# A change to a kernel

A Trainium2 kernel in raw Bass. Each change is traced through the code before it is run; then its result is given, and at the end why.

## The inputs

The reference program's inputs, by name, type and shape:

~~~text
x: float32 [4, 512, 512]
ctx_512: float32 [4, 512, 128]
L0_xattn_W_k: float32 [128, 128]
L0_xattn_b_k: float32 [128]
L0_xattn_ln_gamma: float32 [512]
L0_xattn_ln_beta: float32 [512]
L0_ffn_router_w: float32 [16, 512]
L0_ffn_e_bias: float32 [16]
L0_ffn_gate_up_proj: float32 [16, 384, 512]
L0_ffn_down_proj: float32 [16, 512, 192]
L0_ffn_shared_gate_w: float32 [192, 512]
L0_ffn_shared_up_w: float32 [192, 512]
L0_ffn_shared_down_w: float32 [512, 192]
L1_xattn_Wq: float32 [512, 512]
L1_xattn_Wkv_expand: float32 [1024, 128]
L1_xattn_Wout: float32 [512, 512]
L1_ffn_W1: float32 [2048, 512]
L1_ffn_W2: float32 [512, 2048]
~~~

## The kernel

This version passes the check below. Parts that the changes do not touch are left out, as marked.

~~~python
from contextlib import ExitStack
import numpy as np
import concourse.bass as bass
from concourse import mybir
ACT = mybir.ActivationFunctionType
ALU = mybir.AluOpType
F32 = mybir.dt.float32
F16 = mybir.dt.float16
I16 = mybir.dt.int16
I32 = mybir.dt.int32
U32 = mybir.dt.uint32
AX = mybir.AxisListType
P = 128
B, S, H = 4, 512, 512
T = B * S
NT = T // P
TB = S // P
# ... lines 18 to 21 left out
NH, HD = 16, 32
HG = P // HD
NG = NH // HG
QT = T * TOPK // P + E
XS, WS, HS, QS = 2048.0, 256.0, 16.0, 16.0
# ... lines 27 to 34 left out
class Scope:
    def __init__(self, nc, stage):
        self.nc, self.stage, self.stack, self.made = nc, stage, ExitStack(), []
    def __enter__(self):
        return self
    def __exit__(self, *e):
        if self.made and e[0] is None:
            with self.nc.Block() as block:
                @block.sync
                def _(sp):
                    for sem in self.made:
                        sp.sem_clear(sem)
        return self.stack.__exit__(*e)
    def sb(self, name, shape, dt=F32):
        return self.stack.enter_context(self.nc.sbuf_tensor(f"{self.stage}_{name}", shape, dt))
    def ps(self, name, shape, dt=F32):
        return self.stack.enter_context(self.nc.psum_tensor(f"{self.stage}_{name}", shape, dt))
    def sems(self, names):
        made = [self.stack.enter_context(self.nc.semaphore(f"{self.stage}_{n}")) for n in names.split()]
        self.made += made
        return made
# ... lines 56 to 59 left out
def attention0(nc, d, W, logits, ident):
    with Scope(nc, "a0") as s:
# ... lines 62 to 121 left out
        with s.block() as block:
# ... lines 123 to 167 left out
            def _(act):
                with act.Fori(0, B) as b:
                    def split_hi(c):
                        e, (at, n, hi, lo), k = chunk_of(b, c)
                        act.wait_ge(w_in[k], b * (PERB // 2) * 16 + (c // 2) * 16 + 16)
                        act.activation(W[:, bass.ds(e, 1), hi:hi + n].rearrange("p a n -> p (a n)"),
                                       stage[:, k, 0:n], ACT.Copy, scale=WS).then_inc(w_hi, 1)
# ... lines 175 to 258 left out
            def _(dve):
# ... lines 260 to 262 left out
                with dve.Fori(0, B // 2) as bb:
                    for j in range(2):
                        b = bb * 2 + j
                        def split_lo(c):
# ... lines 267 to 269 left out
                            nc.vector.scalar_tensor_tensor(
                                W[rows, bass.ds(e, 1), lo:lo + n].rearrange("p a n -> p (a n)"), stage[rows, k, 0:n], WS,
# ... lines 272 to 344 left out
def routing(nc, d, W, logits, route):
    slots, weights, tokens, experts = route
    NQ = NT + QT
    with Scope(nc, "rt") as s:
# ... lines 349 to 357 left out
        before = s.sb("before", [P, P])
# ... lines 359 to 384 left out
        (bias_in, made, setup, ex_done, step, m_done, rank_done, count_done, w_hi, w_lo) = s.sems(
            "bias_in made setup ex_done step m_done rank_done count_done w_hi w_lo")
# ... lines 387 to 391 left out
        with s.block() as block:
# ... lines 393 to 400 left out
            def _(pool):
                pool.iota(iota[:], pattern=[[1, P]], base=0, channel_multiplier=0, allow_small_or_imprecise_dtypes=True).then_inc(setup, 1)
                pool.iota(tokid[:], pattern=[[P, NT]], base=0, channel_multiplier=1, allow_small_or_imprecise_dtypes=True).then_inc(setup, 1)
                pool.memset(ones[:], 1.0).then_inc(made, 1)
                pool.wait_ge(made, 1)
                pool.affine_select(out=before[:], in_=ones[:], compare_op=ALU.is_gt, fill=0.0, base=0,
                                   pattern=[[1, P]], channel_multiplier=-1).then_inc(setup, 1)
                pool.memset(carry[:, 0], 0.0).then_inc(setup, 1)
                pool.memset(scan[:], 0.0).then_inc(setup, 1)
            @block.scalar
            def _(act):
                act.activation(ex[:], logits[:], ACT.Exp, scale=-1.0).then_inc(ex_done, 1)
                for c, (at, n, hi, lo) in enumerate(CHUNKS):
                    act.wait_ge(w_in[c % 2], 16 * (c // 2) + 16)
                    act.activation(W[:, E, hi:hi + n], stage[:, c % 2, 0:n], ACT.Copy, scale=WS).then_inc(w_hi, 1)
            @block.tensor
            def _(pe):
                pe.wait_ge(setup, 5)
# ... lines 419 to 434 left out
            def _(dve):
# ... lines 436 to 455 left out
                dve.wait_ge(setup, 5)
# ... lines 457 to 503 left out
                for c, (at, n, hi, lo) in enumerate(CHUNKS):
                    dve.wait_ge(w_hi, c + 1)
                    rows = slice(64, P) if hi == lo else slice(0, P)
                    v.scalar_tensor_tensor(W[rows, E, lo:lo + n], stage[rows, c % 2, 0:n], WS, W[rows, E, hi:hi + n],
# ... lines 508 to 512 left out
def experts_ffn(nc, d, W, route, ident16):
    slots, weights, tokens, experts = route
    NQ = NT + QT
    with Scope(nc, "ex") as s:
# ... lines 517 to 536 left out
        def at(i, q):
            return i + q // 2, q % 2
        with s.block() as block:
# ... lines 540 to 601 left out
            def _(act):
# ... lines 603 to 606 left out
                def gate(i, j):
                    act.wait_ge(gu_done[j], i + 1)
                    act.wait_ge(h_done[j], i)
                    act.activation(silu[:, j], gu_ps[j][:, 0:EI], ACT.Silu, scale=1.0 / (XS * WS)).then_inc(silu_done[j], 1)
                def copy_y(i, j):
                    act.wait_ge(y_done[j], i + 1)
                    act.wait_ge(y_out[j], i * 16)
                    act.activation(y[:, j], y_ps[j][:], ACT.Copy, scale=1.0 / (HS * WS)).then_inc(y_copied[j], 1)
# ... lines 615 to 626 left out
            def _(dve):
                v = nc.vector
                def inner(i, j):
                    dve.wait_ge(silu_done[j], i + 1)
                    v.scalar_tensor_tensor(h[:, j], gu_ps[j][:, EI:2 * EI], HS / (XS * WS), silu[:, j],
# ... lines 632 to 662 left out
def at(i, q):
    return i + q // 2, q % 2
# ... lines 665 to 680 left out
def combine(nc, d, route, xnT, L, ident16):
    slots, weights, tokens, experts = route
    CH = L_N // (NT // 2)
    with Scope(nc, "co") as s:
# ... lines 685 to 701 left out
        with s.block() as block:
# ... lines 703 to 743 left out
                gather(*at(0, 0))
                with pool.Fori(0, NT // 2 - 1) as i:
                    for q in (0, 1):
                        gather(*at(i, q + 1))
                        power(*at(i, q))
                gather(*at(0, NT - 1))
                power(*at(0, NT - 2))
                power(*at(0, NT - 1))
            @block.scalar
            def _(act):
                with act.Fori(0, NT // 2) as i:
                    act.wait_ge(w_in, 16 * i + 16)
                    act.activation(L[:, 0, bass.ds(i * CH, CH)], stage[:], ACT.Copy, scale=WS).then_inc(w_hi, 1)
                    for j in range(2):
                        act.wait_ge(xn_set[j], i + 1)
                        act.wait_ge(tr_done[j], i)
                        act.activation(pair[:, j, 0:H], xn[:, j], ACT.Copy, scale=XS).then_inc(hi_set[j], 1)
                        act.wait_ge(tr_done[j], i + 1)
                        act.activation(xnT[:, :, :, bass.ds((i * 2 + j) * P, P)].rearrange("p s k n -> p (s k) n"),
                                       tr_ps[j][:], ACT.Copy).then_inc(tr_copied[j], 1)
            @block.tensor
            def _(pe):
                with pe.Fori(0, NT // 2) as i:
                    for j in range(2):
                        pe.wait_ge(lo_set[j], i + 1)
                        pe.wait_ge(tr_copied[j], i)
                        for k in range(2 * KC):
                            last = pe.transpose(tr_ps[j][:, k], pair[:, j, k * P:(k + 1) * P], ident16[:])
                        last.then_inc(tr_done[j], 1)
            @block.vector
            def _(dve):
                v = nc.vector
                with dve.Fori(0, NT // 2) as i:
                    for j in range(2):
                        dve.wait_ge(x_in[j], 32 * i + 32)
                        n = TOPK + 1
                        v.tensor_tensor(xa[:, j], xa[:, j], xb[:, j], ALU.add).then_inc(acc[j], 1)
                        dve.wait_ge(gathered[j], 16 * TOPK * (i + 1))
                        for k in range(TOPK):
                            dve.wait_ge(acc[j], i * n + k + 1)
                            v.scalar_tensor_tensor(xa[:, j], yk[:, j, k], weights[:, bass.ds(i * 2 + j, 1), k], xa[:, j],
                                                   ALU.mult, ALU.add).then_inc(acc[j], 1)
                        normalise_tile(nc, dve, acc[j], i * n + n, xa[:, j], j, i, c, (stat, aggr, var_set, rstd_set, xn_set, mhalf_set), xn[:, j])
                        dve.wait_ge(hi_set[j], i + 1)
                        v.scalar_tensor_tensor(pair[:, j, H:2 * H], xn[:, j], XS, pair[:, j, 0:H], ALU.mult,
                                               ALU.subtract).then_inc(lo_set[j], 1)
                    dve.wait_ge(w_hi, i + 1)
                    v.scalar_tensor_tensor(L[:, 1, bass.ds(i * CH, CH)], stage[:], WS, L[:, 0, bass.ds(i * CH, CH)],
                                           ALU.mult, ALU.subtract).then_inc(w_lo, 1)
NEG = -60000.0
BIGI = 16384.0
AS = 64.0
def attention1(nc, d, xnT, L, W1, AT):
    U = B * NG
    CH = W1_N // U
    SCALE = 1.0 / (QS * QS * float(np.sqrt(HD)))
    with Scope(nc, "a1") as s:
        qk = s.sb("qk", [P, 2, 4, S], F16)
        NS = 4
        stk = s.sb("stk", [3 * HD + 1, NS, 2, HG, S], F16)
        vv = s.sb("vv", [P, 2, TB, P])
        pT = s.sb("pT", [P, 2, HG, S])
        rec = s.sb("rec", [P, S])
        o = s.sb("o", [P, S])
        mx = s.sb("mx", [P, 2, HG * TB])
        m16 = s.sb("m16", [P, HG * TB], F16)
        mT = s.sb("mT", [HG * TB, P], F16)
        ones = s.sb("ones", [P, HD])
        zero = s.sb("zero", [P, P], F16)
        bigI = s.sb("bigI", [P, P], F16)
        ident = s.sb("ident", [P, P], F16)
        hide = s.sb("hide", [P, P], F16)
        hideT = s.sb("hideT", [P, P], F16)
        stage = s.sb("stage", [P, CH])
        a_ps = s.ps("a_ps", [P, S])
        k_ps = s.ps("k_ps", [P, S])
        s_ps = [s.ps(f"s_ps{r}", [P, S]) for r in range(2)]
        sT_ps = [s.ps(f"sT_ps{r}", [P, S]) for r in range(2)]
        o_ps = s.ps("o_ps", [P, S])
        sum_ps = s.ps("sum_ps", [P, S])
# ... lines 824 to 832 stand in the diff
        NST = 3 * HG
        def slot(i, j):
            return (i % (NS // 2)) * 2 + j
        with s.block() as block:
            @block.gpsimd
            def _(pool):
                pool.memset(ones[:], 1.0).then_inc(setup, 1)
                pool.memset(zero[:], 0.0).then_inc(made, 1)
                pool.wait_ge(made, 1)
                def select(out, op, fill, base=0, cm=1, step=-1):
                    pool.affine_select(out=out, in_=zero[:], compare_op=op, fill=fill, base=base, pattern=[[step, P]],
                                       channel_multiplier=cm).then_inc(setup, 1)
                select(bigI[:], ALU.not_equal, BIGI)
# ... lines 846 to 851 stand in the diff
                    made = nc.snap(i * 2 + j + 1)
                    sp.wait_ge(ql, made)
                    sp.wait_ge(kl, made)
                    for h in range(HG):
                        r = slice(h * HD, (h + 1) * HD)
                        for part, which in enumerate((slice(0, 3, 2), slice(1, 3), slice(0, 4, 3))):
                            sp.dma_start(stk[part * HD:(part + 1) * HD, bass.ds(slot(i, j), 1), :, h]
                                         .rearrange("p a w n -> p (a w) n"), qk[r, j, which]).then_inc(stacked[j], 16)
                def max_row(i, j):
                    sp.wait_ge(mT_copied, i * 2 + j + 1)
                    sp.dma_start(stk[3 * HD:3 * HD + 1, bass.ds(slot(i, j), 1), 0].rearrange("p a h (t n) -> p (a h t) n", t=TB),
                                 mT[:]).then_inc(mrow_in, 16)
                def load(u):
                    sp.wait_ge(w_lo, u)
                    sp.dma_start(stage[:], d["w1"][:, bass.ds(u * CH, CH)]).then_inc(w_in, 16)
                def step(i, q, last=False):
                    load(i * 2 + q)
                    max_row(*at(i, q + 1))
                    if not last:
                        stack(*at(i, q + 3))
                for u in range(3):
                    stack(*at(0, u))
                max_row(*at(0, 0))
                with sp.Fori(0, U // 2 - 2) as i:
                    for q in (0, 1):
                        step(i, q)
                step(U // 2 - 2, 0)
                step(U // 2 - 2, 1, last=True)
                step(U // 2 - 1, 0, last=True)
                load(U - 1)
                sp.wait_ge(mrow_in, 16 * U)
            @block.tensor
            def _(pe):
                def values_of(i, j):
                    w = i * 2 + j
                    pe.wait_ge(kl, w + 1)
                    pe.wait_ge(kh, w + 1)
                    row, col = w // NG * S, w % NG * P
                    for t in range(TB):
                        for n, (x, y) in enumerate(((0, 0), (0, 1), (1, 0))):
                            last = pe.matmul(k_ps[:, t * P:(t + 1) * P], L[:, x, bass.ds(row + L_CTX + t * P, P)],
                                             L[:, y, bass.ds(col + L_WKV + H, P)], start=(n == 0), stop=(n == 2))
                    last.then_inc(v_done, 1)
                def queries_of(i, j, m_of=None):
                    w_ = i * 2 + j
                    col, row = w_ % NG * P, w_ // NG * S
                    pe.wait_ge(ql, w_)
                    n = 0
                    for k in range(KC):
                        for w, x in ((0, 0), (0, 1), (1, 0)):
                            if n == 6 and m_of is not None:
                                maxima(*m_of)
                            last = pe.matmul(a_ps[:], L[:, w, bass.ds(col + L_WQ + k * H, P)], xnT[:, x, k, bass.ds(row, S)],
                                             start=(n == 0), stop=(n == 3 * KC - 1))
                            n += 1
                    last.then_inc(q_done, 1)
                    pe.wait_ge(v_copied, w_)
                    if m_of is not None:
                        pe.wait_ge(mT_copied, m_of[0] * 2 + m_of[1] + 1)
                    for n, (w, x) in enumerate(((0, 0), (0, 1), (1, 0))):
                        last = pe.matmul(k_ps[:], L[:, w, bass.ds(col + L_WKV, P)], L[:, x, bass.ds(row + L_CTX, S)],
                                         start=(n == 0), stop=(n == 2))
                    last.then_inc(k_done, 1)
                def maxima(i, j, values=1):
                    pe.wait_ge(m16_set, i * 2 + j + 1)
                    pe.wait_ge(v_copied, i * 2 + j + 1 + values)
# ... lines 918 to 928 stand in the diff
                        pe.matmul(out[:, 0:(t + 1) * P], stacked_rows(3 * HD, i, j, 0, h, t * P, (t + 1) * P),
# ... lines 930 to 940 stand in the diff
                                  stacked_rows(3 * HD + 1, i, j, 0, h, t * P, S), start=True, stop=True)
                        pe.matmul(out[:, 0:P], bigI[:], hideT[:], start=False, stop=True,
                                  skip_group_check=True).then_inc(sT_done[h % 2], 1)
                def values(i, j, t):
                    u = i * 2 + j
                    for r in range(2):
                        pe.wait_ge(sT_used[r], u * 2 * TB + (t + 1) * 2)
                    if t == 0:
                        pe.wait_ge(o_done, u)
                        pe.wait_ge(v_copied, u + 1)
                    for out, what in ((o_ps, vv), (sum_ps, None)):
                        for h in range(HG):
                            r = slice(h * HD, (h + 1) * HD)
                            lhs = ones[:] if what is None else vv[:, j, t, r]
# ... lines 955 to 974 stand in the diff
                        queries_of(*at(i, q + 3), m_of=at(i, q + 1))
                queries_of(*at(0, 0))
                values_of(*at(0, 0))
                queries_of(*at(0, 1))
                values_of(*at(0, 1))
                queries_of(*at(0, 2))
                for h in range(HG):
                    first_pass(*at(0, 0), h)
# ... lines 983 to 988 stand in the diff
                step(U // 2 - 2, 0)
                step(U // 2 - 2, 1, last=True)
                region(at(0, U - 2), at(0, U - 1))
                pe.wait_ge(mT_copied, U - 1)
                maxima(*at(0, U - 1), values=0)
                region(at(0, U - 1))
            @block.scalar
            def _(act):
                def queries_out(i, j):
                    u = i * 2 + j
                    act.wait_ge(q_done, u + 1)
                    act.wait_ge(stacked[j], i * 16 * NST)
                    act.activation(qk[:, j, 0], a_ps[:], ACT.Copy, scale=QS / (XS * WS)).then_inc(qh, 1)
                    act.wait_ge(k_done, u + 1)
                    act.activation(qk[:, j, 2], k_ps[:], ACT.Copy, scale=QS / (WS * WS)).then_inc(kh, 1)
                def values_out(i, j):
                    act.wait_ge(v_done, i * 2 + j + 1)
                    act.wait_ge(av_done[j], i * TB)
                    act.activation(vv[:, j].rearrange("p t n -> p (t n)"), k_ps[:], ACT.Copy, scale=1.0 / (WS * WS)).then_inc(v_copied, 1)
                def copy_max(i, j):
                    act.wait_ge(mT_done, i * 2 + j + 1)
                    act.wait_ge(mrow_in, 16 * (i * 2 + j))
                    act.activation(mT[:], mT_ps, ACT.Copy).then_inc(mT_copied, 1)
                def exps(i, j):
                    u = i * 2 + j
                    for t in range(TB):
                        if t == 0:
                            act.wait_ge(av_done[1 - j], (i + j) * TB)
                        elif t >= 2:
                            act.wait_ge(av_done[j], i * TB + t - 1)
                        for h in range(HG):
                            act.wait_ge(sT_done[h % 2], u * 2 * TB + t * 2 + h // 2 + 1)
                            act.activation(pT[:, t % 2, h, t * P:S], sT_ps[h % 2][:, 0:S - t * P], ACT.Exp, scale=SCALE)\
                                .then_inc(sT_used[h % 2], 1)
                def output(i, j):
                    u = i * 2 + j
                    act.wait_ge(o_done, u + 1)
                    act.activation(AT[:, 0, bass.ds(u % NG, 1), bass.ds(u // NG * S, S)].rearrange("p a n -> p (a n)"),
                                   o[:], ACT.Copy, scale=AS).then_inc(ah, 1)
                def split(u):
                    act.wait_ge(w_in, 16 * u + 16)
                    act.activation(W1[:, 0, bass.ds(u * CH, CH)], stage[:], ACT.Copy, scale=WS).then_inc(w_hi, 1)
                def step(i, q, last=False):
                    exps(*at(i, q))
                    values_out(*at(i, q + 2))
                    copy_max(*at(i, q + 1))
                    if not last:
                        queries_out(*at(i, q + 3))
                    output(*at(i, q))
                    split(i * 2 + q)
                queries_out(*at(0, 0))
                values_out(*at(0, 0))
                queries_out(*at(0, 1))
                values_out(*at(0, 1))
                queries_out(*at(0, 2))
                copy_max(*at(0, 0))
                with act.Fori(0, U // 2 - 2) as i:
                    for q in (0, 1):
                        step(i, q)
                step(U // 2 - 2, 0)
                step(U // 2 - 2, 1, last=True)
                exps(*at(0, U - 2))
                copy_max(*at(0, U - 1))
                output(*at(0, U - 2))
                split(U - 2)
                exps(*at(0, U - 1))
                output(*at(0, U - 1))
                split(U - 1)
            @block.vector
            def _(dve):
                v = nc.vector
                def project(i, j):
                    u = i * 2 + j
                    dve.wait_ge(qh, u + 1)
                    v.scalar_tensor_tensor(qk[:, j, 1], a_ps[:], QS / (XS * WS), qk[:, j, 0], ALU.mult, ALU.subtract).then_inc(ql, 1)
                    dve.wait_ge(kh, u + 1)
                    v.scalar_tensor_tensor(qk[:, j, 3], k_ps[:], QS / (WS * WS), qk[:, j, 2], ALU.mult, ALU.subtract).then_inc(kl, 1)
                def maxima(i, j):
                    u = i * 2 + j
                    for h in range(HG):
                        for t in range(TB):
                            dve.wait_ge(s_done[t % 2], u * 2 * HG + h * 2 + t // 2 + 1)
                            v.reduce_max(mx[:, j, h * TB + t:h * TB + t + 1], s_ps[t % 2][:, 0:(t + 1) * P], AX.X)\
                                .then_inc(s_used[t % 2], 1)
                    dve.wait_ge(s_used[1], (u + 1) * 2 * HG)
                    dve.wait_ge(s_used[0], (u + 1) * 2 * HG)
                    dve.wait_ge(mT_done, u)
                    v.tensor_scalar(m16[:], mx[:, j], -1.0 / WS, None, ALU.mult).then_inc(m16_set, 1)
                def average(i, j):
                    u = i * 2 + j
                    dve.wait_ge(av_done[j], (i + 1) * TB)
                    v.reciprocal(rec[:], sum_ps[:]).then_inc(rec_done, 1)
                    dve.wait_ge(rec_done, u + 1)
                    dve.wait_ge(ah, u)
                    v.tensor_tensor(o[:], o_ps[:], rec[:], ALU.mult).then_inc(o_done, 1)
                def output(i, j):
                    u = i * 2 + j
                    dve.wait_ge(ah, u + 1)
                    v.scalar_tensor_tensor(AT[:, 1, bass.ds(u % NG, 1), bass.ds(u // NG * S, S)].rearrange("p a n -> p (a n)"),
                                           o[:], AS, AT[:, 0, bass.ds(u % NG, 1), bass.ds(u // NG * S, S)].rearrange("p a n -> p (a n)"),
                                           ALU.mult, ALU.subtract).then_inc(al, 1)
                def split(u):
                    dve.wait_ge(w_hi, u + 1)
                    v.scalar_tensor_tensor(W1[:, 1, bass.ds(u * CH, CH)], stage[:], WS, W1[:, 0, bass.ds(u * CH, CH)],
                                           ALU.mult, ALU.subtract).then_inc(w_lo, 1)
                def step(i, q, last=False):
                    maxima(*at(i, q + 1))
                    average(*at(i, q))
                    if not last:
# ... lines 1098 to 1104 stand in the diff
                with dve.Fori(0, U // 2 - 2) as i:
                    for q in (0, 1):
                        step(i, q)
                step(U // 2 - 2, 0)
                step(U // 2 - 2, 1, last=True)
                step(U // 2 - 1, 0, last=True)
                average(*at(0, U - 1))
                output(*at(0, U - 1))
                split(U - 1)
def project_out(nc, d, xnT, L, W2, AT, x3, ident16):
    CH = W2_N // (NT // 2)
    with Scope(nc, "po") as s:
        xn = s.sb("xn", [P, 2, H])
        pair = s.sb("pair", [P, 2, 2 * H], F16)
        stage = s.sb("stage", [P, CH])
        mhalf = s.sb("mhalf", [P, 1])
        c = {"st": s.sb("st", [P, 2, 6]), "mv": s.sb("mv", [P, 2, 2]), "var": s.sb("var", [P, 2]), "rstd": s.sb("rstd", [P, 2])}
        o_ps = [s.ps(f"o_ps{j}", [P, H]) for j in range(2)]
        tr_ps = [s.ps(f"tr_ps{j}", [P, 2 * KC, P], F16) for j in range(2)]
        def duo(name):
            return s.sems(f"{name}0 {name}1")
        o_done, x3_done, stat, aggr, var_set, rstd_set, xn_set, hi_set, lo_set, tr_done, tr_copied = [
            duo(n) for n in "o_done x3_done stat aggr var_set rstd_set xn_set hi_set lo_set tr_done tr_copied".split()]
        x_in, mhalf_set, w_in, w_hi, w_lo = s.sems("x_in mhalf_set w_in w_hi w_lo")
        with s.block() as block:
            @block.sync
            def _(sp):
                sp.dma_start(x3[:], d["x2"]).then_inc(x_in, 16)
                with sp.Fori(0, NT // 2) as i:
                    sp.wait_ge(w_lo, i)
                    sp.dma_start(stage[:], d["w2"][:, bass.ds(i * CH, CH)]).then_inc(w_in, 16)
            @block.gpsimd
            def _(pool):
                pool.memset(mhalf[:], -0.5).then_inc(mhalf_set, 1)
                pool.wait_ge(mhalf_set, 1)
                with pool.Fori(0, NT // 2) as i:
                    for j in range(2):
                        pool.wait_ge(var_set[j], i + 1)
                        nc.gpsimd.tensor_tensor(c["rstd"][:, j:j + 1], c["var"][:, j:j + 1], mhalf[:], ALU.pow)\
                            .then_inc(rstd_set[j], 1)
            @block.tensor
            def _(pe):
                def out(i, j):
                    pe.wait_ge(x3_done[j], i)
                    n = 0
                    for g in range(NG):
                        for x, w in ((0, 0), (0, 1), (1, 0)):
                            last = pe.matmul(o_ps[j][:], AT[:, x, g, bass.ds((i * 2 + j) * P, P)],
                                             L[:, w, L_WO + g * H:L_WO + (g + 1) * H], start=(n == 0), stop=(n == 3 * NG - 1))
                            n += 1
                    last.then_inc(o_done[j], 1)
                def transposes(i, j):
                    pe.wait_ge(lo_set[j], i + 1)
                    pe.wait_ge(tr_copied[j], i)
                    for k in range(2 * KC):
                        last = pe.transpose(tr_ps[j][:, k], pair[:, j, k * P:(k + 1) * P], ident16[:])
                    last.then_inc(tr_done[j], 1)
                out(*at(0, 0))
                out(*at(0, 1))
                with pe.Fori(0, NT // 2 - 1) as i:
                    for q in (0, 1):
                        out(*at(i, q + 2))
                        transposes(*at(i, q))
                transposes(*at(0, NT - 2))
                transposes(*at(0, NT - 1))
            @block.scalar
            def _(act):
                with act.Fori(0, NT // 2) as i:
                    act.wait_ge(w_in, 16 * i + 16)
                    act.activation(W2[:, 0, bass.ds(i * CH, CH)], stage[:], ACT.Copy, scale=WS).then_inc(w_hi, 1)
                    for j in range(2):
                        act.wait_ge(xn_set[j], i + 1)
                        act.wait_ge(tr_done[j], i)
                        act.activation(pair[:, j, 0:H], xn[:, j], ACT.Copy, scale=XS).then_inc(hi_set[j], 1)
                        act.wait_ge(tr_done[j], i + 1)
                        act.activation(xnT[:, :, :, bass.ds((i * 2 + j) * P, P)].rearrange("p s k n -> p (s k) n"),
                                       tr_ps[j][:], ACT.Copy).then_inc(tr_copied[j], 1)
            @block.vector
            def _(dve):
                v = nc.vector
                dve.wait_ge(x_in, 16)
                with dve.Fori(0, NT // 2) as i:
                    for j in range(2):
                        x = x3[:, bass.ds(i * 2 + j, 1), :].rearrange("p a n -> p (a n)")
                        dve.wait_ge(o_done[j], i + 1)
                        v.scalar_tensor_tensor(x, o_ps[j][:], 1.0 / (AS * WS), x, ALU.mult, ALU.add).then_inc(x3_done[j], 1)
# ... lines 1191 to 1195 left out
                    v.scalar_tensor_tensor(W2[:, 1, bass.ds(i * CH, CH)], stage[:], WS, W2[:, 0, bass.ds(i * CH, CH)],
                                           ALU.mult, ALU.subtract).then_inc(w_lo, 1)
GS = 16.0
def ffn1(nc, d, xnT, W1, W2, x3):
# ... lines 1200 to 1202 left out
    with Scope(nc, "ff") as s:
# ... lines 1204 to 1214 left out
        with s.block() as block:
# ... lines 1216 to 1246 left out
            def _(act):
                with act.Fori(0, B) as b:
                    def scaled(i, j):
# ... lines 1250 to 1252 left out
                        act.activation(hq[:, j], h_ps[j][:], ACT.Copy, scale=10.0 / (XS * WS)).then_inc(hq_done[j], 1)
# ... lines 1254 to 1263 left out
            def _(dve):
                v = nc.vector
                with dve.Fori(0, B) as b:
# ... lines 1267 to 1279 left out
                    for t in range(TB):
                        x = x3[:, bass.ds(b * TB + t, 1), :].rearrange("p a n -> p (a n)")
                        v.scalar_tensor_tensor(x, y_ps[t][:], 1.0 / (GS * WS), x, ALU.mult, ALU.add).then_inc(out_added, 1)
# ... lines 1283 to 1288 left out
def build(nc, d):
# ... lines 1290 to 1293 left out
    with Scope(nc, "k") as s:
# ... lines 1295 to 1297 left out
        (made,) = s.sems("made")
        with Scope(nc, "l0") as l0:
# ... lines 1300 to 1302 left out
            with s.block() as block:
                @block.gpsimd
                def _(pool):
                    pool.memset(ident[:], 0.0).then_inc(made, 1)
                    pool.wait_ge(made, 1)
                    pool.affine_select(out=ident[:], in_=ident[:], compare_op=ALU.not_equal, fill=1.0, base=0,
                                       pattern=[[-1, P]], channel_multiplier=1).then_inc(made, 1)
                    pool.wait_ge(made, 2)
                    nc.gpsimd.tensor_copy(ident16[:], ident[:]).then_inc(made, 1)
                    pool.wait_ge(made, 3)
# ... lines 1313 to 1361 left out
~~~

## The check

Each version is built for the chip and then run in the instruction-level simulator with its race detector on. The run must end, and the outputs must be finite and agree with the reference within bounds. A version can fail by a data race, a semaphore race, a deadlock, NaN or inf, wrong values, a read of memory that it has not written, or a refusal by the build. The simulator fills memory that was never written with NaN and refuses most reads of bytes that still belong to an earlier tile.

## Change 1, to the kernel above

~~~diff
--- before.py
+++ after.py
@@ -824,9 +824,9 @@
         mT_ps = k_ps[0:HG * TB, 0:P // 2].bitcast(F16)
         def duo(name):
             return s.sems(f"{name}0 {name}1")
-        (made, setup, q_done, k_done, v_done, qh, ql, kh, kl, v_copied, mrow_in, m16_set, mT_done, mT_copied,
+        (made, setup, row_set, q_done, k_done, v_done, qh, ql, kh, kl, v_copied, mrow_in, m16_set, mT_done, mT_copied,
          rec_done, o_done, ah, al, w_in, w_hi, w_lo) = s.sems(
-            "made setup q_done k_done v_done qh ql kh kl v_copied mrow_in m16_set mT_done mT_copied "
+            "made setup row_set q_done k_done v_done qh ql kh kl v_copied mrow_in m16_set mT_done mT_copied "
             "rec_done o_done ah al w_in w_hi w_lo")
         s_done, s_used, sT_done, sT_used, av_done, stacked = [
             duo(n) for n in "s_done s_used sT_done sT_used av_done stacked".split()]
@@ -846,6 +846,8 @@
                 select(ident[:], ALU.not_equal, 1.0)
                 select(hide[:], ALU.is_ge, NEG)
                 select(hideT[:], ALU.is_ge, NEG, cm=-1, step=1)
+                pool.wait_ge(setup, 5)
+                pool.memset(stk[3 * HD:3 * HD + 1, :, 1], WS).then_inc(row_set, 1)
             @block.sync
             def _(sp):
                 def stack(i, j):
@@ -918,11 +920,11 @@
                     pe.transpose(mT_ps, m16[:], ident[:]).then_inc(mT_done, 1)
                 def stacked_rows(rows, i, j, which, h, a, b):
                     return stk[0:rows, bass.ds(slot(i, j), 1), which, h, a:b].rearrange("p a n -> p (a n)")
-                def first_pass(i, j, h):
+                def first_pass(i, j, h, ts=range(TB)):
                     u = i * 2 + j
                     if h == 0:
                         pe.wait_ge(stacked[j], (i + 1) * 16 * NST)
-                    for t in range(TB):
+                    for t in ts:
                         n = u * 2 * HG + h * 2 + t // 2
                         pe.wait_ge(s_used[t % 2], n)
                         out = s_ps[t % 2]
@@ -930,11 +932,11 @@
                                   stacked_rows(3 * HD, i, j, 1, h, 0, (t + 1) * P), start=True, stop=True)
                         pe.matmul(out[:, t * P:(t + 1) * P], bigI[:], hide[:], start=False, stop=True,
                                   skip_group_check=True).then_inc(s_done[t % 2], 1)
-                def second_pass(i, j, t):
+                def second_pass(i, j, t, hs):
                     u = i * 2 + j
                     if t == 0:
                         pe.wait_ge(mrow_in, (u + 1) * 16)
-                    for h in range(HG):
+                    for h in hs:
                         pe.wait_ge(sT_used[h % 2], u * 2 * TB + t * 2 + h // 2)
                         out = sT_ps[h % 2]
                         pe.matmul(out[:, 0:S - t * P], stacked_rows(3 * HD + 1, i, j, 1, h, t * P, (t + 1) * P),
@@ -955,20 +957,20 @@
                             last = pe.matmul(out[r, t * P:S], lhs, pT[:, t % 2, h, t * P:S], start=(t == 0),
                                              stop=(t == TB - 1), tile_position=(0, h * HD), skip_group_check=True)
                     last.then_inc(av_done[j], 1)
-                def region(now, nxt=None):
-                    second_pass(*now, 0)
-                    if nxt:
-                        first_pass(*nxt, 0)
-                    for t in range(1, TB):
-                        second_pass(*now, t)
-                        values(*now, t - 1)
-                        if nxt:
-                            first_pass(*nxt, t)
+                def region(now, nxt=None, values_for=None):
+                    for t in range(TB):
+                        for half in range(2):
+                            second_pass(*now, t, (2 * half, 2 * half + 1))
+                            if nxt:
+                                first_pass(*nxt, t, (2 * half, 2 * half + 1))
+                        if t > 0:
+                            values(*now, t - 1)
+                    if values_for:
+                        values_of(*values_for)
                     values(*now, TB - 1)
-                pe.wait_ge(setup, 6)
+                pe.wait_ge(setup, 5)
                 def step(i, q, last=False):
-                    region(at(i, q), at(i, q + 1))
-                    values_of(*at(i, q + 2))
+                    region(at(i, q), at(i, q + 1), values_for=at(i, q + 2))
                     if last:
                         maxima(*at(i, q + 1))
                     else:
@@ -983,6 +985,7 @@
                 pe.wait_ge(kl, 3)
                 maxima(*at(0, 0))
                 pe.wait_ge(mT_copied, 1)
+                pe.wait_ge(row_set, 1)
                 with pe.Fori(0, U // 2 - 2) as i:
                     for q in (0, 1):
                         step(i, q)
@@ -1098,7 +1101,6 @@
                         project(*at(i, q + 3))
                     output(*at(i, q))
                     split(i * 2 + q)
-                v.memset(stk[3 * HD:3 * HD + 1, :, 1], WS).then_inc(setup, 1)
                 for u in range(3):
                     project(*at(0, u))
                 maxima(*at(0, 0))
~~~

### Trace

1. The hunks, in order.
- Semaphores: `row_set` is added to both the tuple and the name string, at the same place.
- gpsimd: `pool.wait_ge(setup, 5)`, then a memset of `stk[96:97, :, 1]` that increments `row_set`.
- `first_pass` gains `ts` and `second_pass` gains `hs`. Banks `s_ps`, `sT_ps`; semaphores `s_used`, `s_done`, `sT_used`, `sT_done`.
- `region` is reordered, and `values_of` (bank `k_ps`, `v_done`) moves ahead of the last `values`. The PE start wait goes from `setup` 6 to 5.
- PE waits for `row_set` 1 before its loop.
- DVE loses the memset with its `setup` increment.

2. Names and counts. Both lists read made, setup, row_set, q_done, so unpacking agrees. `setup` receives ones (1) and the selects bigI, ident, hide, hideT (4), which makes 5, all from gpsimd. The former sixth was the DVE memset. Both waits for 5 can be met, and only by the full set. `row_set` has one increment and one wait. `Scope.__exit__` clears it in a later block, as it is in `self.made`.

3. The new operand. `stk` is [97, 4, 2, 4, 512] F16 in SBUF. The slice `[96:97, :, 1]` is one partition starting at 96, with 4 slots × 4 heads × 512 elements, where the slot step is 4096 elements. That is a partition plus at most three free dims. GpSimd may write SBUF, the dtype is 2 bytes and aligned, and 256.0 is exact in fp16. It touches no PSUM, so the GpSimd restriction does not apply.

4. Is anything reading row 96 of which=1 before the memset? `first_pass` uses `stacked_rows(3 * HD, ...)`, rows 0..95. Only `second_pass` uses 97 rows. Its first call is in `step(0, 0)`, after `pe.wait_ge(row_set, 1)`. The engine-attached increment fires at completion, when the writes have landed. The prologue has only queries, values_of, first_pass and maxima.

5. Does the memset overlap a DMA that used to follow it? The old DVE memset preceded `project(0)`, so every stack DMA came later. Now `stack` may run alongside, but it writes partitions 0..95. `max_row(0)` writes partition 96 in `bass.ds(slot(i, j), 1), 0`, the which=0 half. Per slot, which=0 is elements 0..2047 and which=1 is 2048..4095. The bytes are disjoint, so missing order is harmless. Nobody else writes the which=1 row.

6. Do the split calls cover each tile once, in the consumer's order? `first_pass(*nxt, t, (2*half, 2*half+1))` binds h=t and ts=(0,1), then (2,3). The four trips give h=0..3, each with t=0..3. DVE `maxima` walks h, then t, with `s_done[t % 2] >= u*8 + h*2 + t//2 + 1`, the same order. `second_pass` gives h=(0,1), then (2,3) for each t, matching `exps`. The `stacked` and `mrow_in` waits repeat with the same value. The prologue `first_pass(*at(0, 0), h)` uses the default range(4).

7. Can the new PE order cycle with ACT? Take u=0.
- t=0: h=0,1 need `sT_used` 0; h=2,3 need 1, from exps(0; t=0, h=0,1). That exps waits for `av_done[1] >= 0`.
- t=1: h=0,1 need 2; h=2,3 need 3, from exps t=1, which has no additional wait. Then values(0) needs 2 per semaphore.
- t=2: h=2 needs `sT_used[0] >= 5`, from exps t=2, h=0. That waits for `av_done[0] >= 1`, values(0), already issued at the end of trip 1.
- t=3: h=2 needs 7, whose exps waits for `av_done[0] >= 2`, values(1), issued at the end of trip 2.

At u=5 (i=2, j=1) the bases are 40 for `sT_used` and 8 for `av_done[1]`, with the same shape. At t=0 exps waits for `av_done[0] >= 12`, the final values of unit 4, in the previous region. The last region, u=U-1, has the same waits without a next unit.

8. Can it cycle with DVE? values(u, 0) now stands behind all of first_pass(u+1) for h=0 and h=1. At u=0, h=1, t=3 waits for `s_used[1] >= 8 + 2 + 1 = 11`. That needs DVE maxima(1) to have processed h=0 and h=1, t=1. DVE reaches maxima(1) straight after its prologue project(0..2) and maxima(0), whose PE and ACT sources are all before the loop. At u=5, maxima(6) follows average(4), project(7), output(4), split(4). Those need `av_done[0]` 12, `qh`/`kh` 8, `ah` 5 and `w_hi` 5. They come from PE's step 4, ACT's step 4 and load(4), none from region 5. values(5, 0) waits for `o_done >= 5`, average(4), which precedes maxima(6). The chain only goes backwards in units.

9. Is `k_ps` free when `values_of(u+2)` runs earlier? It waits for `kl >= u+3` and `kh >= u+3`. For u=0 that is 3, supplied by the prologue, so DVE and ACT have read k of unit 2. But the bank also holds `mT_ps`: the prologue `maxima(*at(0, 0))` transposes there after k of unit 2. ACT's read is closed by `pe.wait_ge(mT_copied, 1)` before the loop. For u=5, `queries_of(7, m_of=5)` places maxima(5) ahead, waits for `mT_copied >= 6`, then writes k of unit 7, and `kl >= 8` guards the overwrite. At u=U-3, values_of(U-1) sees the same, since step U-4 ran queries_of(U-1). Its following maxima(U-2) waits for `v_copied >= U`, so the value bank has been read by then.

10. Does the swap with `values(now, 3)` endanger `vv` or cause a hang? ACT `values_out(u+2)` needs `v_done >= u+3` and `av_done[j] >= (i+1)*4`. At u=0, the second is 4, after values(0, 3). So `vv[:, 0]` is overwritten only once its last reader has finished. values(0, 3) needs `sT_used >= 8`, from exps(0, 3), which ACT runs before `values_out`. PE's values_of waits on nothing in ACT's current step. For u=U-2 and U-1 `values_for` is absent, and `values=0` in maxima(U-1) asks for `v_copied >= U`, met.

11. Accumulation state. `o_ps` and `sum_ps` groups stay open across values_of, which targets the separate `k_ps` tile and bank. The Trainium skill's PSUM page confines a start-flag clear to the output's own 2 KiB bank and written quadrants, so those sums survive. Each `s_ps` and `sT_ps` output completes its two-matmul sequence inside one h or t trip, so cutting at a half never splits one.

12. Slot reuse. `stack(u+3)` writes slot (u+3)%4, that of unit u-1. It waits for `ql >= u+4`, after queries_of(u+3), which PE issues after region(u). All reads of unit u-1, the last of them in region(u-1), are then complete since MATMULs complete in order. max_row(u+1) waits for `mT_copied >= u+2`, also after region(u), and its slot's previous reader was unit u-3.

13. Weighing. No count disagrees, no new wait depends on work behind it, and no buffer loses its guard. The riskiest new accesses are the earlier `k_ps` write, closed by `kl`/`kh >= w + 1` with the `mT_copied` waits, and the unordered row memset, closed by disjoint bytes and `pe.wait_ge(row_set, 1)`. The small residue is a detector coarser than bytes on the strided memset. The forecast is a pass.

Verdict before the run: it passes the check (chance of passing: 92 in 100).

### Result

The version passed the check.

## Why change 1 passed

A near version failed with a data race:

~~~text
RaceCondition: Serialization hazard (Pool instruction with Q7 core 6 writing SBUF partitions 96-111 then Pool instruction with Q7 core 0 writing SBUF partitions 96-111): the earlier instruction is Pool instruction #373 and engine Pool is only synchronized with Pool instructions through #369 when the current instruction issues; two Q7 cores both reading, or both writing, the same 16 SBUF partitions at the same time can corrupt data and hang the Pool engine (seen on trn2 hardware). Make the Pool engine wait for the earlier instruction's completion before it issues the current one.
Earlier instruction:
[cut]
~~~

From that version to this one:

~~~diff
--- before.py
+++ after.py
@@ -847,4 +847,5 @@
                 select(hide[:], ALU.is_ge, NEG)
                 select(hideT[:], ALU.is_ge, NEG, cm=-1, step=1)
+                pool.wait_ge(setup, 5)
                 pool.memset(stk[3 * HD:3 * HD + 1, :, 1], WS).then_inc(row_set, 1)
             @block.sync
~~~

The easiest place to break is the row memset's move from DVE to Pool. Each `select` writes a [P, P] tile from partition 0, so Q7 core 6 serves partitions 96-111. `stk[3 * HD:3 * HD + 1, :, 1]` starts at partition 96, so there core 0 serves that block. `pool.wait_ge(setup, 5)` keeps the two apart: the ones memset and the four selects give exactly 5 increments, so all must complete before the row memset issues.

The near version lacks only that wait. Its message names core 6 then core 0 writing partitions 96-111, with Pool synchronized through #369 while the earlier instruction is #373. That one is likely the `hideT` select and the current one likely the row memset; the pair's text is cut. The tiles share no bytes, so the hazard is the shared block of 16 partitions.

The deciding rule, two cores both writing the same 16 partitions, comes from the message. The GPSIMD page supplies that consecutive Pool instructions are no barrier between cores. In the kernel before the change the row memset ran on DVE, so this Pool pair did not exist.

The rest holds too: `row_set` precedes the first 97-row read, and the half-head calls match the order of `exps` and DVE `maxima`.

On a chip. No chip run of this version is shown, and a pass in the simulator leaves that open.

The trace in hindsight. Step 2 came nearest to what decided the case: it counted 1 + 4 = 5 and saw that the wait needs the full set. It treated this as bookkeeping and never asked what the wait protects. Step 3 noted the start at partition 96 but not which Q7 core serves it, and step 13 ranked `k_ps` and the byte-disjoint row as the risks, leaving this one unnamed. Recounted: `s_used` 11 at u=0, `sT_used` 5 and 7, `av_done` 12 at unit 5, and `v_copied` U at the end all hold. The pass settles step 13's doubt about a detector coarser than bytes for the row memset beside the stack DMAs, in the simulator only.

To carry over. When a Pool write with a nonzero start partition is added after Pool instructions that start at 0, map each 16-partition block to its Q7 core in both, and find the completion wait between them even where the tiles share no bytes.
